# A change to a kernel

A Trainium2 kernel in raw Bass. Each change is traced through the code before it is run; then its result is given, and at the end why.

## The inputs

The reference program's inputs, by name, type and shape:

~~~text
L0_attn_x: float32 [32, 256, 128]
L0_attn_wq: float32 [128, 1024]
L0_attn_wk_down: float32 [128, 64]
L0_attn_wv_down: float32 [128, 64]
L0_attn_wk_up: float32 [32, 128]
L0_attn_wv_up: float32 [32, 128]
L0_attn_wo: float32 [1024, 128]
L0_ffn_switch_w: float32 [128, 8]
L0_ffn_switch_b: float32 [8]
L0_ffn_w1: float32 [8, 128, 512]
L0_ffn_b1: float32 [8, 512]
L0_ffn_w2: float32 [8, 512, 128]
L0_ffn_b2: float32 [8, 128]
L1_attn_w_qkv: float32 [384, 128]
L1_attn_w_out: float32 [128, 128]
L1_attn_b_out: float32 [128]
L1_ffn_w_gate: int32 [384, 128]
L1_ffn_w_up: int32 [384, 128]
L1_ffn_w_down: int32 [128, 384]
L2_attn_ln_gamma: float32 [128]
L2_attn_ln_beta: float32 [128]
L2_attn_W_in: float32 [128, 512]
L2_attn_b_in: float32 [512]
L2_attn_conv_w: float32 [256, 3]
L2_attn_conv_b: float32 [256]
L2_attn_W_delta: float32 [256, 256]
L2_attn_b_delta: float32 [256]
L2_attn_W_out: float32 [256, 128]
L2_attn_b_out: float32 [128]
L2_ffn_W1: float32 [8, 512, 128]
L2_ffn_b1: float32 [8, 512]
L2_ffn_W2: float32 [8, 128, 512]
L2_ffn_b2: float32 [8, 128]
L3_attn_w_in: float32 [256, 128]
L3_attn_b_in: float32 [256]
L3_attn_w_a: float32 [128, 1, 32]
L3_attn_b_a: float32 [128]
L3_attn_w_b: float32 [128, 1, 32]
L3_attn_b_b: float32 [128]
L3_attn_w_out: float32 [128, 256]
L3_attn_b_out: float32 [128]
L3_ffn_wqkv: float32 [2, 128, 1536]
L3_ffn_q_scale: float32 [2, 64]
L3_ffn_k_scale: float32 [2, 64]
L3_ffn_wo: float32 [2, 512, 128]
L3_ffn_ln_g: float32 [2, 128]
L3_ffn_ln_b: float32 [2, 128]
L3_ffn_w1: float32 [2, 128, 682]
L3_ffn_b1: float32 [2, 682]
L3_ffn_w2: float32 [2, 341, 128]
L3_ffn_b2: float32 [2, 128]
~~~

## The kernel

This version passes the check below. Parts that the changes do not touch are left out, as marked.

~~~python
import itertools
from contextlib import ExitStack
import numpy as np
import concourse.bass as bass
from concourse import mybir
F32 = mybir.dt.float32
I32 = mybir.dt.int32
U32 = mybir.dt.uint32
BF16 = mybir.dt.bfloat16
ALU = mybir.AluOpType
ACT = mybir.ActivationFunctionType
AX = mybir.AxisListType
P = 128
B, T = 32, 256
N = B * T
C = 512
ROUNDS = N // (2 * C)
PAIRS = B // 2
EPS = 1e-5
NEG = -3.0e38
PRIME = 64
# ... lines 22 to 31 left out
class Step:
    def __init__(self, sem, by):
        self.sem, self.by, self.base, self.per = sem, by, by * PRIME, 0
        self.inc = (sem, by)
    def at(self, i, n=0):
        first = self.base + (n + 1) * self.by
        return (self.sem, i * (self.per * self.by) + first)
class Stage:
    def __init__(self, rounds, early=(), **per):
        self.rounds, self.early, self.per = rounds, early, per
    def __enter__(self):
        for name, per in self.per.items():
            STEPS[name].per = per
            STEPS[name].base += (name in self.early) * per * STEPS[name].by
    def __exit__(self, *_):
        for name, per in self.per.items():
            STEPS[name].base += self.rounds * per * STEPS[name].by
            STEPS[name].per = 0
STEPS = {}
NUMBER = []
COMPUTE = [
    "mean", "centered", "squared", "variance", "deviation", "logged", "scaled", "normed", "copied",
    "projected", "freed_act", "freed_dve", "scores", "masked", "rowmax", "exps", "turned", "turned_sb",
    "mixed", "rowsum", "widened", "attended", "table", "sumsq", "rnorm", "straight", "crossed", "rotated", "unit",
    "up", "act_a", "act_b", "gated", "down", "silu", "weighed", "added", "prep", "prep_sb",
    "m1", "m2", "m3", "m4", "v1", "v2", "v3", "v4", "v5", "v6", "v7", "v8", "v9", "a1", "a2", "a3",
    "a4", "g1", "g2", "g3", "g4", "g5", "t_add", "first",
# ... lines 59 to 64 stand in the diff
def cols(i, u, width, parts=2):
    return bass.ds(i * (parts * width) + u * width, width)
def build(nc, a, out):
    ctx = ExitStack()
    with ctx:
        def keep(name, shape, dt=F32):
            return ctx.enter_context(nc.sbuf_tensor(name, shape, dt))
        STEPS.clear()
        NUMBER.clear()
        for n in COMPUTE:
            STEPS[n] = Step(ctx.enter_context(nc.semaphore(n)), 1)
        for n in MOVES:
            STEPS[n] = Step(ctx.enter_context(nc.semaphore(n)), 16)
        for n in POOL_MOVES:
            STEPS[n] = Step(ctx.enter_context(nc.semaphore(n)), 16)
            STEPS[n].base = 0
        m = {
            "x": keep("x_res", [P, N]),
            "xn": keep("xn", [P, N + T]),
            "s": keep("s_branch", [P, N]),
            "ident": keep("ident", [P, P]),
            "mean": keep("mean_matrix", [P, P]),
# ... lines 87 to 91 left out
        ps = ctx.enter_context(nc.psum_tensor("banks", [P, 8, C], F32))
        start(nc, m, a)
        first_layer(nc, ps, m, a)
        layer_norm(nc, ps, m, m["x"], m["xn"])
        linear_attention(nc, ps, m, a)
        integer_ffn(nc, ps, m, a)
        layer_norm(nc, ps, m, m["x"], m["xn"])
        layer_norm(nc, ps, m, m["xn"], m["s"], (a["L2_attn_ln_gamma"], a["L2_attn_ln_beta"]))
        scan_mixer(nc, ps, m, a)
        grouped_ffn(nc, ps, m, a)
        layer_norm(nc, ps, m, m["x"], m["xn"])
        conv_mixer(nc, ps, m, a)
        for layer in range(DEPTH):
            local_attention(nc, ps, m, a, layer)
            with nc.sbuf_tensor(f"h_norm{layer}", [P, N], F32) as h:
                layer_norm(nc, ps, m, m["xn"], h, (a["L3_ffn_ln_g"][layer], a["L3_ffn_ln_b"][layer]), shifted=True)
                gelu_ffn(nc, ps, m, a, layer, h)
        finish(nc, m, out)
def on_chip(nc, mem):
    NUMBER.append(len(NUMBER))
    return lambda name, *shape, dt=F32: mem.enter_context(nc.sbuf_tensor(f"{name}_{NUMBER[-1]}", list(shape), dt))
def bank(ps, n, *shape):
    size = int(np.prod(shape))
    v = ps[:, n, 0:size]
    if len(shape) == 1:
        return v
    names = "abc"[:len(shape)]
    return v.rearrange(f"p ({' '.join(names)}) -> p {' '.join(names)}", **dict(zip(names[1:], shape[1:])))
def start(nc, m, a):
    S = STEPS
    with nc.Block() as block:
# ... lines 123 to 127 left out
        def _(pool):
# ... lines 129 to 135 left out
            pool.wait_ge(S["g1"].sem, PRIME + 2)
            pool.affine_select(out=m["ident"][:], in_=m["ident"][:], compare_op=ALU.not_equal, fill=1.0,
                               base=0, pattern=[[-1, P]], channel_multiplier=1)
            for qb in range(2):
                pool.affine_select(out=m["causal"][:, qb, :], in_=m["causal"][:, qb, :], compare_op=ALU.is_ge,
                                   fill=NEG, base=qb * P, pattern=[[-1, T]], channel_multiplier=1)
                last = pool.affine_select(out=m["band"][:, qb, :], in_=m["band"][:, qb, :], compare_op=ALU.is_ge,
                                          fill=NEG, base=qb * P, pattern=[[-1, T]], channel_multiplier=1)
            last.then_inc(S["g1"].sem, 1)
            pool.wait_ge(S["g1"].sem, PRIME + 3)
# ... lines 146 to 151 left out
    S = STEPS
# ... lines 153 to 162 left out
    S = STEPS
    R = ROUNDS
    with ExitStack() as mem:
        gate = on_chip(nc, mem)("gate", P, 2, C)
        with Stage(R, silu=2, weighed=2, added=2), nc.Block() as block:
# ... lines 168 to 173 left out
                        act.wait_ge(S["first"].sem, PRIME)
# ... lines 175 to 185 left out
                        sp.wait_ge(S["first"].sem, PRIME)
# ... lines 187 to 189 left out
    S = STEPS
# ... lines 191 to 195 left out
def layer_norm(nc, ps, m, src, dst, affine=None, shifted=False):
    S, W = STEPS, 4
    R = N // (W * C)
    with ExitStack() as mem:
        buf = on_chip(nc, mem)
# ... lines 201 to 209 left out
        with Stage(R, mean=W, centered=W, squared=W, variance=W, logged=W, deviation=W, scaled=W, normed=W,
                   copied=W), nc.Block() as block:
# ... lines 212 to 214 left out
                    pool.memset(hs[:], 0.0).then_inc(S["first"].sem, 1)
                    pool.wait_ge(S["first"].sem, S["first"].base + 1)
# ... lines 217 to 275 left out
def shift_in(pool, dst, src, i, u, width, free, parts=2, first=None):
    S = STEPS
    seqs = width // T
    pool.wait_ge(*free)
    pool.wait_ge(S["first"].sem, PRIME)
    for b in range(seqs):
        at = (i * (parts * width) + u * width if first is None else first) + b * T
        pool.tensor_copy(dst[0:64, b, :], src[0:64, bass.ds(at, T)])
        last = pool.tensor_copy(dst[64:128, b, 1:T], src[64:128, bass.ds(at, T - 1)])
# ... lines 285 to 300 left out
        buf = on_chip(nc, mem)
# ... lines 302 to 330 left out
def first_norm(nc, ps, m, a, r, w, rows, sorted_x):
    S, R = STEPS, ROUNDS * 2
    with ExitStack() as mem:
        buf = on_chip(nc, mem)
        xc, sq, sd = buf("ln_xc", P, 4, C), buf("ln_sq", P, 4, C), buf("ln_sd", P, 2, C)
        both, sb, zeros = buf("ident_switch", P, P + EXPERTS), buf("switch_b", P, EXPERTS), buf("zero_rows", P, 8, P)
# ... lines 337 to 342 left out
        def tokens(c):
            return slice(c * C, (c + 1) * C)
        def tile_bank(c, k):
            return 4 + 2 * (c % 2) + k // 2, (k % 2) * (P + EXPERTS)
        with Stage(R, mean=1, centered=1, squared=1, variance=1, logged=1, deviation=1, normed=1, turned=1, turned_sb=1,
# ... lines 348 to 351 left out
                pool.memset(zeros[:], 0.0).then_inc(S["g5"].sem, 1)
# ... lines 353 to 356 left out
                sp.wait_ge(S["g5"].sem, S["g5"].base + 1)
# ... lines 358 to 361 left out
            def _(pe):
                pe.wait_ge(S["g5"].sem, S["g5"].base + 1)
                for c in range(R + 4):
# ... lines 365 to 373 left out
                    if c >= 4:
                        pe.wait_ge(*S["normed"].at(c, -4))
                        pe.wait_ge(*S["v1"].at(c, -6))
                        for k in range(4):
                            b, at = tile_bank(c, k)
                            first = (c - 4) * C + k * P
# ... lines 380 to 417 left out
                        dve.tensor_tensor(m["xn"][:, tokens(c - 2)], xc[:, (c - 2) % 4], sd[:, c % 2], ALU.mult)\
# ... lines 419 to 421 left out
        with Stage(1, prep=1, prep_sb=1), nc.Block() as block:
# ... lines 423 to 439 left out
                dve.tensor_scalar(w["wq"][:].rearrange("p c l -> p (c l)"), ps[:, 0, 0:2 * P], float(P) ** -0.5, None,
                                  ALU.mult)
                dve.tensor_copy(w["wv"][:], bank(ps, 1, 2, P)).then_inc(*S["prep_sb"].inc)
def latent_attention(nc, ps, m, w, first_pair, pairs, move, weights):
    S = STEPS
    W = 3 * P
    with ExitStack() as mem:
        buf = on_chip(nc, mem)
        wq, wk, wv, wvd, hide, one = (w[n] for n in ("wq", "wk", "wv", "wvd", "hide", "one"))
        xf = buf("xf", P, 2, T)
# ... lines 450 to 515 left out
        with Stage(pairs, **names), Stage(1, moved0=TOK), nc.Block() as block:
# ... lines 517 to 563 left out
                            pool.tensor_copy(xf[:, u], m["xn"][:, at:at + T]).then_inc(*S["copied"].inc)
# ... lines 565 to 571 left out
            def _(act):
                act.preload_act_table_set("exp_and_others")
                def exps(i, j):
# ... lines 575 to 579 left out
                    for e in range(2):
                        head = 4 * c + 2 * s + e
                        for qb in range(2):
                            span = slice(qb * P, P + qb * T)
                            last = act.activation(pr[:, j % 2, e, span], ps[:, 2 * s + e, span], ACT.Exp,
                                                  bias=nm[:, s, qb, e:e + 1], accum_out=sums[:, u, qb, head:head + 1])
# ... lines 586 to 608 left out
                                act.wait_ge(S["first"].sem, PRIME)
# ... lines 610 to 649 left out
    S = STEPS
    E = EXPERTS
    with ExitStack() as mem:
        buf = on_chip(nc, mem)
# ... lines 654 to 656 left out
        before, ones = buf("before", P, P), buf("ones", P, E * TOK)
# ... lines 658 to 664 left out
        with Stage(1, v1=25, a1=1, m1=1), nc.Block() as block:
# ... lines 666 to 673 left out
                pool.memset(ones[:], 1.0).then_inc(S["g5"].sem, 1)
                pool.wait_ge(S["g5"].sem, S["g5"].base + 1)
                pool.tensor_copy(nums[:], ints[:])
                pool.affine_select(out=before[:], in_=before[:], compare_op=ALU.is_ge, fill=0.0, base=-1,
                                   pattern=[[1, P]], channel_multiplier=-1).then_inc(S["g5"].sem, 1)
            @block.tensor
            def _(pe):
                pe.wait_ge(S["g5"].sem, S["g5"].base + 2)
# ... lines 682 to 691 left out
                dve.wait_ge(S["g5"].sem, S["g5"].base + 2)
# ... lines 693 to 751 left out
def expert_tiles(nc, ps, m, r, up_w, down_w, bias2, sorted_x, sorted_y):
    S = STEPS
    R, LAG = TILES // 8, 2
    with ExitStack() as mem:
        buf = on_chip(nc, mem)
# ... lines 757 to 759 left out
        with Stage(R, made, turned=2, copied=2, up=8, gated=8, act_a=8, down=8, added=8, g1=8, g2=8, fetched0=1,
# ... lines 761 to 768 left out
                        sp.wait_ge(S["first"].sem, PRIME)
                        sp.dma_start(tile_rows(sorted_y, i * 8 + 4 * u, 4), ys[:, u]).then_inc(*S[f"stored{u}"].inc)
                        sp.wait_ge(*S["turned"].at(i, u - 1))
                        sp.wait_ge(S["first"].sem, PRIME)
# ... lines 773 to 785 left out
            def _(pe):
                pass_over(pe, "turned", 0, 1)
                turn(pe, -1, 1)
                with pe.Fori(0, R) as i:
                    for n in range(8 + LAG):
                        if n < 8:
                            pe.wait_ge(*S["g1"].at(i, n - 1))
                            if n % 4 == 0:
                                pe.wait_ge(*S["copied"].at(i, n // 4 - 1))
# ... lines 795 to 811 left out
            def _(pool):
                with pool.Fori(0, R) as i:
                    for n in range(8):
                        e = pool.value_load(r["tile"][0:1, bass.ds(i * 8 + n, 1)], min_val=0, max_val=EXPERTS - 1)
                        pool.wait_ge(*S["added"].at(i, n - 4))
                        pool.wait_ge(S["first"].sem, PRIME)
# ... lines 818 to 820 left out
            def take_w1(act, i, n):
# ... lines 822 to 824 left out
                act.wait_ge(S["first"].sem, PRIME)
# ... lines 826 to 837 left out
            def keep_turned(dve, i, event):
                dve.wait_ge(*S["turned"].at(i, event))
                dve.wait_ge(*S["up"].at(i, 3 if event else -1))
                dve.tensor_copy(xt[:, 1 - event], ps[:, 0]).then_inc(*S["copied"].inc)
            @block.vector
            def _(dve):
                pass_over(dve, "copied", 0, 1)
                dve.wait_ge(*S["turned"].at(-1, 1))
                dve.tensor_copy(xt[:, 0], ps[:, 0]).then_inc(*S["copied"].inc)
                with dve.Fori(0, R) as i:
                    for n in range(8 + LAG):
                        if n < 8:
                            dve.wait_ge(*S["up"].at(i, n))
                            dve.wait_ge(*S["down"].at(i, n - 4))
                            dve.tensor_tensor(hs[:, n % 4], bank(ps, 2 + n % 2, FT0, P),
                                              w1[:, n % 2, FF0:].unsqueeze(2).to_broadcast([P, FT0, P]), ALU.add)\
                                .then_inc(*S["gated"].inc)
                        d = n - LAG
                        if d >= 0:
# ... lines 857 to 859 left out
                            dve.tensor_tensor(ys[:, d // 4, d % 4], ps[:, 4 + d % 2, 0:P], w2[:, d % 4, FF0:], ALU.add)\
# ... lines 861 to 865 left out
def gate_tokens(nc, ps, m, r, got):
    S, R = STEPS, ROUNDS * 2
    with ExitStack() as mem:
        gate = on_chip(nc, mem)("gate", P, 2, C)
        with Stage(R, silu=1, turned=1, weighed=1, added=1), nc.Block() as block:
            @block.scalar
            def _(act):
                act.preload_act_table_set("silu_and_others")
                for c in range(R):
                    for k in range(4):
                        t = 4 * c + k
                        last = act.activation(got[:, t], got[:, t], ACT.Silu, scale=r["prob"][:, t:t + 1])
                    last.then_inc(*S["silu"].inc)
            @block.tensor
            def _(pe):
                for c in range(R):
                    pe.wait_ge(*S["silu"].at(c, 0))
                    pe.wait_ge(*S["weighed"].at(c, -4))
                    for k in range(4):
                        mm = pe.transpose(ps[:, c % 4, k * P:(k + 1) * P], got[:, 4 * c + k], m["ident"][:])
                    mm.then_inc(*S["turned"].inc)
            @block.vector
            def _(dve):
                for c in range(R + 1):
                    if c < R:
                        dve.wait_ge(*S["turned"].at(c, 0))
                        dve.wait_ge(*S["added"].at(c, -2))
                        dve.tensor_tensor(gate[:, c % 2], ps[:, c % 4], m["s"][:, c * C:(c + 1) * C], ALU.mult)\
                            .then_inc(*S["weighed"].inc)
                    if c >= 1:
                        x = m["x"][:, (c - 1) * C:c * C]
# ... lines 897 to 917 stand in the diff
                pool.affine_select(out=view, in_=view, compare_op=ALU.is_ge, fill=0.0, base=0,
                                   pattern=[[-HD1, P // HD1], [0, HD1]], channel_multiplier=1)\
                    .then_inc(S["g5"].sem, 1)
                pool.wait_ge(S["g5"].sem, S["g5"].base + 2)
# ... lines 922 to 1018 stand in the diff
    FT = HID1 // P
    with ExitStack() as mem:
        buf = on_chip(nc, mem)
        raw = buf("raw", P, 3, HID1, dt=I32)
        w = buf("w_deq", P, 3, HID1)
        sg, hd, gate = buf("silu_gate", P, 2, C), buf("hid1", P, 2, C), buf("gate", P, 2, C)
        load(nc, [(raw[:, 0], a["L1_ffn_w_gate"]), (raw[:, 1], a["L1_ffn_w_up"]),
                  (raw[:, 2].rearrange("p (f d) -> p f d", f=FT),
                   a["L1_ffn_w_down"].rearrange("(f p) d -> p f d", p=P))])
        with Stage(R, up=2 * FT, act_a=2 * FT, gated=2 * FT, m1=2 * FT, silu=2, weighed=2, added=2), nc.Block() as block:
            @block.tensor
            def _(pe):
                pe.wait_ge(S["g5"].sem, S["g5"].base + 2)
                with pe.Fori(0, R) as i:
                    for u in range(2):
                        for f in range(FT + 1):
                            h = FT * u + f
                            if f < FT:
                                pe.wait_ge(*S["gated"].at(i, h - 2))
                                for g in range(2):
                                    mm = pe.matmul(ps[:, 2 * (h % 2) + g, :], w[:, g, f * P:(f + 1) * P],
                                                   m["xn"][:, cols(i, u, C)], start=True, stop=True)
                                mm.then_inc(*S["up"].inc)
                            if f >= 1:
# ... lines 1043 to 1047 left out
                                mm.then_inc(*S["m1"].inc)
            @block.scalar
            def _(act):
                act.preload_act_table_set("silu_and_others")
                with act.Fori(0, R) as i:
                    for u in range(2):
# ... lines 1054 to 1057 left out
                        act.wait_ge(*S["m1"].at(i, FT * (u + 1) - 1))
# ... lines 1059 to 1061 left out
            def _(dve):
                dve.tensor_copy(w[:], raw[:]).then_inc(S["g5"].sem, 1)
                dve.wait_ge(S["g5"].sem, S["g5"].base + 1)
                dve.tensor_scalar(w[:], w[:], float(np.float32(1.0 / 127.0)), None, ALU.mult).then_inc(S["g5"].sem, 1)
                with dve.Fori(0, R) as i:
                    for u in range(2):
                        for h in range(FT * u, FT * (u + 1)):
                            dve.wait_ge(*S["act_a"].at(i, h))
                            dve.wait_ge(*S["m1"].at(i, h - 2))
# ... lines 1071 to 1075 left out
def scan_mixer(nc, ps, m, a):
    S, R = STEPS, 2 * ROUNDS
    IT = INNER // P
    E = T + 1
    with ExitStack() as mem:
        buf = on_chip(nc, mem)
        win, wdel, wout = buf("win2", P, 2 * INNER), buf("wdel", P, IT, INNER), buf("wout2", P, IT, P)
        bin_, cw, cb = buf("bin2", P, 2 * IT), buf("cw", P, IT, TAPS2), buf("cb", P, IT)
        bdel, bout = buf("bdel", P, IT), buf("bout2", P, 1)
# ... lines 1085 to 1098 left out
        def tokens(c):
            return slice(c * C, (c + 1) * C)
# ... lines 1101 to 1104 left out
        with Stage(1, prep=3, prep_sb=1, value_ps=R, high_ps=R, padded=R, tapped=R, convolved=R, value=2 * R, gate_ps=2 * R, gate=2 * R, delta_ps=2 * R, tanh=2 * R, delta=2 * R,
                   b_scan=2 * R, swept=2 * R, both=2 * R, fused=2 * R, o_ps=R, added=R), nc.Block() as block:
            @block.tensor
            def _(pe):
# ... lines 1109 to 1134 left out
                def project(c):
                    pe.wait_ge(*S["fused"].at(0, IT * c + 1))
                    pe.wait_ge(*S["added"].at(0, c - 2))
                    for n in range(IT):
                        mm = pe.matmul(ps[:, 6 + c % 2], wout[:, n], fu[:, c % 2, n], start=(n == 0), stop=(n == IT - 1))
                    mm.then_inc(*S["o_ps"].inc)
# ... lines 1141 to 1152 left out
            def _(act):
# ... lines 1154 to 1164 left out
                for c in range(R):
# ... lines 1166 to 1168 left out
                    act.activation(val[:, c % 2, 0], ps[:, 0], ACT.Silu, bias=conv_b[:, 0:1]).then_inc(*S["value"].inc)
# ... lines 1170 to 1187 left out
            def _(pool):
# ... lines 1189 to 1192 left out
                for c in range(R):
                    for q in range(IT):
# ... lines 1195 to 1197 left out
                        pool.tensor_scalar(dl[:, c % 2, q, :, 0:T], by_seq(th[:, c % 2, q]), 0.5, 0.5, ALU.mult, ALU.add)\
                            .then_inc(*S["delta"].inc)
            @block.vector
            def _(dve):
                rows = cwrow[:].rearrange("p (e k) -> p k e", k=TAPS2)[:, :, 0:P]
                first, second = m["ident"][:, 0:1], m["ident"][:, 1:2]
                dve.tensor_tensor(wtap[:], win[:, 0:P].unsqueeze(1).to_broadcast([P, TAPS2, P]), rows, ALU.mult)
                dve.tensor_scalar(wout[:], wout[:], -0.25, None, ALU.mult)
                dve.tensor_scalar(half_b[:, 0], bin_[:, IT:], 0.5, None, ALU.mult)
                dve.tensor_scalar(half_b[:, 1], bdel[:], 0.5, None, ALU.mult)
                dve.scalar_tensor_tensor(minus[:], first, -1.0, second, ALU.mult, ALU.subtract)
                dve.scalar_tensor_tensor(edge[:], rows[:, 1], first, rows[:, 0], ALU.mult, ALU.add)
                dve.tensor_tensor(tap2[:], bin_[:, 1:2], cw[:, 1, 2:3], ALU.mult)
                dve.tensor_reduce(conv_b[:], cw[:, 0], AX.X, ALU.add).then_inc(*S["prep"].inc)
                dve.wait_ge(*S["prep"].at(0, 0))
                dve.scalar_tensor_tensor(edge[:], edge[:], minus[:, 0:1], brow[:, 0:P], ALU.mult, ALU.mult)
                dve.tensor_tensor(tap2[:], tap2[:], cb[:, 1:2], ALU.add)
                dve.tensor_tensor(conv_b[:], conv_b[:], bin_[:, 0:1], ALU.mult).then_inc(*S["prep"].inc)
                dve.wait_ge(*S["prep"].at(0, 1))
                dve.tensor_tensor(conv_b[:], conv_b[:], cb[:, 0:1], ALU.add).then_inc(*S["prep"].inc)
                dve.wait_ge(*S["prep_sb"].at(0, 0))
                def out(c):
                    dve.wait_ge(*S["o_ps"].at(0, c))
                    dve.scalar_tensor_tensor(m["s"][:, tokens(c)], ps[:, 6 + c % 2], bout[:, 0:1], m["xn"][:, tokens(c)],
                                             ALU.add, ALU.add).then_inc(*S["added"].inc)
                def convolve(c):
                    done = cv[:, c % 2]
                    dve.wait_ge(*S["padded"].at(0, c))
                    dve.scalar_tensor_tensor(by_seq(done), vp[:, c % 2, :, 1:1 + T], cw[:, 1, 1:2], by_seq(done),
                                             ALU.mult, ALU.add).then_inc(*S["tapped"].inc)
                    dve.wait_ge(*S["tapped"].at(0, c))
                    dve.scalar_tensor_tensor(by_seq(done), vp[:, c % 2, :, 0:T], cw[:, 1, 0:1], by_seq(done),
                                             ALU.mult, ALU.add).then_inc(*S["convolved"].inc)
                convolve(0)
                for c in range(R):
                    for q in range(IT):
                        dve.wait_ge(*S["tanh"].at(0, IT * c + q))
# ... lines 1235 to 1244 stand in the diff
                        dve.wait_ge(*S["delta"].at(0, IT * c + q))
                        dve.tensor_tensor_scan(flat(sc[:, q, 0]), d, b, 0.0, ALU.mult, ALU.add)
                        dve.tensor_tensor_scan(flat(sc[:, q, 1])[:, ::-1], d[:, ::-1], b[:, ::-1], 0.0, ALU.mult, ALU.add)\
                            .then_inc(*S["swept"].inc)
                    for q in range(IT):
                        dve.wait_ge(*S["swept"].at(0, IT * c + q))
                        dve.tensor_tensor(sc[:, q, 0, :, 0:T], sc[:, q, 0, :, 0:T], sc[:, q, 1, :, 0:T], ALU.add)\
                            .then_inc(*S["both"].inc)
                    for q in range(IT):
                        dve.wait_ge(*S["both"].at(0, IT * c + q))
                        dve.wait_ge(*S["gate"].at(0, IT * c + q))
                        dve.wait_ge(*S["o_ps"].at(0, c - 2))
                        dve.scalar_tensor_tensor(by_seq(fu[:, c % 2, q]), by_seq(gt[:, c % 2, q]), 1.0, sc[:, q, 0, :, 0:T],
                                                 ALU.add, ALU.mult).then_inc(*S["fused"].inc)
                out(R - 1)
def grouped_ffn(nc, ps, m, a):
    S = STEPS
    R = GROUPS // 2
    IT = INTER // P
    with ExitStack() as mem:
        buf = on_chip(nc, mem)
# ... lines 1266 to 1268 left out
        gate = buf("gate", P, 2, C)
        with Stage(R, fetched0=4, fetched1=4, m1=2, v1=2, m2=4, silu=4, weighed=4, added=4), nc.Block() as block:
            @block.sync
            def _(sp):
                with sp.Fori(0, R) as i:
                    for u in range(2):
                        g = i * 2 + u
                        sp.wait_ge(*S["v1"].at(i, u - 2))
                        for dst, src in ((w1[:, u], a["L2_ffn_W1"][bass.ds(g, 1)].rearrange(
# ... lines 1278 to 1282 left out
                            sp.wait_ge(S["first"].sem, PRIME)
                            sp.dma_start(dst, src).then_inc(*S[f"fetched{u}"].inc)
            @block.tensor
            def _(pe):
                with pe.Fori(0, R) as i:
                    for u in range(2):
# ... lines 1289 to 1295 left out
                        mm.then_inc(*S["m1"].inc)
                    for u in range(2):
                        pe.wait_ge(*S["v1"].at(i, u))
                        for c in range(2):
                            k = 2 * u + c
                            pe.wait_ge(*S["silu"].at(i, k - 2))
                            pe.matmul(ps[:, 2 + k % 2, :], wc[:, u], m["xn"][:, bass.ds(i * (4 * C) + k * C, C)],
                                      start=True, stop=True).then_inc(*S["m2"].inc)
            @block.scalar
            def _(act):
                act.preload_act_table_set("silu_and_others")
                with act.Fori(0, R) as i:
                    for k in range(4):
                        act.wait_ge(*S["m2"].at(i, k))
# ... lines 1310 to 1313 left out
            def _(dve):
                with dve.Fori(0, R) as i:
                    for u in range(2):
                        dve.wait_ge(*S["m1"].at(i, u))
                        dve.wait_ge(*S["silu"].at(i, 2 * u + 1 - 4))
                        dve.tensor_tensor(bc[:, u:u + 1], ps[:, u, P:P + 1], b2[:, u:u + 1], ALU.add)
                        dve.tensor_copy(wc[:, u], ps[:, u, 0:P]).then_inc(*S["v1"].inc)
                    for k in range(4):
# ... lines 1322 to 1324 left out
                        dve.tensor_tensor(gate[:, k % 2], gate[:, k % 2], at, ALU.mult).then_inc(*S["weighed"].inc)
                        dve.wait_ge(*S["weighed"].at(i, k))
                        dve.tensor_tensor(x, x, gate[:, k % 2], ALU.add).then_inc(*S["added"].inc)
def conv_mixer(nc, ps, m, a):
    S = STEPS
    SEQS, K = 16, T // BLK
    R = B // SEQS
    ZS, OUTS = SEQS, SEQS // 2
    CS = C // (SEQS * K)
    SETS = BLK // CS
    with ExitStack() as mem:
        buf = on_chip(nc, mem)
# ... lines 1337 to 1339 left out
        win, wout = (m["causal"][:, q].rearrange("p (q e) -> p q e", q=2) for q in range(2))
# ... lines 1341 to 1345 left out
        with nc.Block() as block:
            @block.vector
            def _(dve):
                dve.memset(toep[:, 0], 0.0).then_inc(S["g5"].sem, 1)
            @block.gpsimd
            def _(pool):
                pool.memset(toep[:, 1], 0.0).then_inc(S["g5"].sem, 1)
# ... lines 1353 to 1356 left out
        W = 3 * BLK
# ... lines 1358 to 1366 left out
        with Stage(R, m1=ZS, a1=ZS, v1=ZS, m2=2 * SETS, v2=2 * SETS, a2=SETS, v3=SETS, v4=OUTS, m3=OUTS, a3=OUTS), \
# ... lines 1368 to 1406 left out
                        act.wait_ge(S["first"].sem, PRIME)
# ... lines 1408 to 1410 left out
            def _(dve):
# ... lines 1412 to 1418 left out
                def gate(i, g):
                    dve.wait_ge(*S["a2"].at(i, g))
                    for q in range(2):
                        last = dve.tensor_tensor(zt[:, q, g * CS:(g + 1) * CS],
# ... lines 1423 to 1426 left out
                with dve.Fori(0, R) as i:
# ... lines 1428 to 1439 left out
                    for k in range(OUTS):
                        dve.wait_ge(*S["m3"].at(i, k - 2))
                        for q in range(2):
                            seqs = zt[:, q, :, 2 * k:2 * k + 2]
                            last = dve.transpose(ob[:, k % 2, q].rearrange("p (b k t) -> p b k t", b=2, k=K),
# ... lines 1445 to 1447 left out
QT_AT, OUT_AT, Q_AT, KT_AT, K_AT, V_AT, OT_AT = range(7)
def local_attention(nc, ps, m, a, layer):
    S = STEPS
    QW = HEADS * DH
    R = TOK // 4
    with ExitStack() as mem:
        buf = on_chip(nc, mem)
# ... lines 1455 to 1461 left out
        va, vm = buf("v_tok", P, 4, QW), buf("v_mixed", P, QW)
# ... lines 1463 to 1486 left out
        def pe_scores(pe, i, k):
            tb, b0 = k % 2, 2 * (k % 2)
# ... lines 1489 to 1513 left out
        def pe_mix(pe, i, k, h):
            tb = k % 2
# ... lines 1516 to 1533 left out
        def pe_turn_qk(pe, i, k, j, name):
# ... lines 1535 to 1537 left out
            for c in range(4):
                first = (name == "kt") * QW + c * P
# ... lines 1540 to 1544 left out
        per.update(copied=2, v_mixed=2, g2=2, exps=8, turned=8, turned_sb=8, mixed=8)
        with Stage(R, **per), nc.Block() as block:
            @block.gpsimd
            def _(pool):
                pool.memset(hf[:], 0.0).then_inc(S["g5"].sem, 1)
                pool.wait_ge(S["g5"].sem, S["g5"].base + 2)
                for tb in range(2):
                    for w in range(2):
                        pool.tensor_tensor(tab[:, tb, 2 * w], rope[:, tb, 2 * w], qks[:, w], ALU.mult)
                        last = pool.tensor_tensor(
# ... lines 1555 to 1557 left out
                last.then_inc(S["g5"].sem, 1)
                pool.wait_ge(S["g5"].sem, S["g5"].base + 3)
                def slot(i, k):
# ... lines 1561 to 1570 left out
                    if here(i, k + 2):
                        heads = by_head(st[:, k % 2, QW:])
# ... lines 1573 to 1576 left out
                    if k % 2 == 0 and here(i, k + 4):
                        first = (i * 2 + k // 2 + 2) * T
# ... lines 1579 to 1582 left out
                    if here(i, k + 3):
# ... lines 1584 to 1587 left out
                        for w in range(2):
                            at = slice(w * QW, (w + 1) * QW)
                            last = pool.tensor_tensor(
# ... lines 1591 to 1632 left out
            def _(act):
                act.preload_act_table_set("natural_log_exp_and_others")
                def exps(i, k, h):
# ... lines 1636 to 1639 left out
                    for n in range(4):
                        head = 4 * h + n
                        c, par = divmod(head, 2)
                        last = act.activation(pr[:, k % 2, head], ps[:, 2 * (k % 2) + par, c * P:(c + 1) * P], ACT.Exp,
                                              scale=rn[:, k % 4, head:head + 1], bias=nm[:, k % 2, 4 * par + c:4 * par + c + 1],
# ... lines 1645 to 1691 left out
            def _(dve):
# ... lines 1693 to 1699 left out
                dve.wait_ge(S["g5"].sem, S["g5"].base + 3)
# ... lines 1701 to 1704 left out
                def slot(i, k):
# ... lines 1706 to 1726 left out
                    if here(i, k - 3):
                        xn = m["xn"][:, bass.ds((i * 4 + k - 3) * P, P)]
                        dve.wait_ge(*S["o_ps"].at(i, k - 3))
                        dve.wait_ge(S["first"].sem, PRIME)
# ... lines 1731 to 1736 left out
                        dve.tensor_scalar(ss[:], ss[:], 1e-24, None, ALU.max).then_inc(*S["v1"].inc)
# ... lines 1738 to 1745 left out
                    if here(i, k + 3):
# ... lines 1747 to 1750 left out
                        for w in range(2):
                            at = slice(w * QW, (w + 1) * QW)
                            last = dve.tensor_tensor(by_head(st[:, n, at]), by_head(qk[:, n, at]),
# ... lines 1754 to 1757 left out
def gelu_ffn(nc, ps, m, a, layer, h_in):
    S, R = STEPS, ROUNDS
    FT = 3
    with ExitStack() as mem:
        buf = on_chip(nc, mem)
# ... lines 1763 to 1766 left out
        with Stage(R, up=2 * FT, act_a=2 * FT, gated=2 * FT, m1=2 * FT, added=2), nc.Block() as block:
# ... lines 1768 to 1787 left out
            def _(act):
                act.preload_act_table_set("gelu_and_others")
                with act.Fori(0, R) as i:
                    for h in range(2 * FT):
                        act.wait_ge(*S["up"].at(i, h))
                        act.wait_ge(*S["gated"].at(i, h - 2))
                        act.activation(gg[:, h % 2], ps[:, 2 * (h % 2) + 1, :], ACT.Gelu,
                                       bias=b1[:, 1, h % FT:h % FT + 1]).then_inc(*S["act_a"].inc)
            @block.vector
            def _(dve):
                with dve.Fori(0, R) as i:
                    for u in range(2):
# ... lines 1800 to 1804 left out
                        xn = m["xn"][:, cols(i, u, C)]
# ... lines 1806 to 1808 left out
def rope_tables():
# ... lines 1810 to 1812 left out
    base = (half + 0.4 * DH) / (1.4 * DH)
    scale = base[None, :] ** ((t - T // 2) / float(WINDOW // 2))[:, None]
    freqs, scale = np.concatenate([freqs, freqs], -1), np.concatenate([scale, scale], -1)
# ... lines 1816 to 1854 left out
~~~

## The check

Each version is built for the chip and then run in the instruction-level simulator with its race detector on. The run must end, and the outputs must be finite and agree with the reference within bounds. A version can fail by a data race, a semaphore race, a deadlock, NaN or inf, wrong values, a read of memory that it has not written, or a refusal by the build. The simulator fills memory that was never written with NaN and refuses most reads of bytes that still belong to an earlier tile.

## Change 1, to the kernel above

~~~diff
--- before.py
+++ after.py
@@ -59,6 +59,8 @@
     "spread", "spread_sb", "q_ps", "q_sb", "k_ps", "k_sb", "v_ps", "v_sb", "o_ps", "o_sb",
     "v_mixed", "rawmax", "qt_ps", "qt_sb", "kt_ps", "kt_sb", "ot_ps", "ot_sb",
     "value_ps", "high_ps", "padded", "tapped", "convolved", "value", "gate_ps", "gate", "delta_ps", "tanh", "delta", "b_scan", "swept", "both", "fused",
+    "kv_ps", "k_exp", "k_relu", "q_exp", "q_relu", "k_phi", "q_phi", "heads_ps", "k_sum", "k_heads", "kv_heads", "num_ps",
+    "den_ps", "den", "z_inv",
 ]
 MOVES = ["loaded", "stored", "fetched0", "fetched1", "stored0", "stored1"]
 POOL_MOVES = ["moved0", "moved1"]
@@ -897,21 +899,31 @@
                         dve.wait_ge(*S["weighed"].at(c, -1))
                         dve.tensor_tensor(x, x, gate[:, (c - 1) % 2], ALU.add).then_inc(*S["added"].inc)
 def linear_attention(nc, ps, m, a):
-    S = STEPS
+    S, R = STEPS, 2 * ROUNDS
+    KV_AT, Q_AT, HEADS_AT, DEN_AT, OUT_AT = 0, 2, 3, 5, 6
     with ExitStack() as mem:
         buf = on_chip(nc, mem)
         wq, wout, bout, blocks = buf("wqkv1", P, 3 * P), buf("wout1", P, P), buf("bout1", P, 1), buf("blocks", P, P)
-        xf, ks, kx, kp = buf("xf", P, 2, T), buf("k_min", P, 2, 2, P), buf("k_exp", P, 2, 2, P), buf("k_phi", P, 2, 2, P)
-        va = buf("v_one", P, 2, 2, P + 1)
-        qs, qx, qp = buf("q_min", P, 2, T), buf("q_exp", P, 2, T), buf("q_phi", P, 2, T)
-        kv, kd = buf("kv_heads", P, 2, P), buf("k_heads", P, 2, P)
-        z, y = buf("z_inv", P, 2, T), buf("y1", P, 2, T)
+        ke, kr, kp = buf("k_exp", P, 2, 4, P), buf("k_relu", P, 2, 4, P), buf("k_phi", P, 2, 4, P)
+        qe, qr, qp = buf("q_exp", P, 2, C), buf("q_relu", P, 2, C), buf("q_phi", P, 2, C)
+        va = buf("v_one", P, 2, 4, P + 1)
+        kv, ksum, kd = buf("kv_heads", P, 2, 2, P), buf("k_sum", P, 2, 2), buf("k_heads", P, 2, 2, P)
+        z, y = buf("z_inv", P, 2, C), buf("y1", P, 2, C)
+        tiny = buf("tiny", P, 1)
         load(nc, [(wq[:], a["L1_attn_w_qkv"]), (wout[:], a["L1_attn_w_out"]), (bout[:], column(a["L1_attn_b_out"]))])
-        with Stage(PAIRS, copied=2, projected=2, m1=2, m2=2, m3=2, m4=2, v1=2, v2=2, v3=2, v4=2, v5=2, v6=2, v7=2,
-                   v8=2, a1=2, a2=2, a3=2, a4=2), nc.Block() as block:
+        def tokens(c):
+            return slice(c * C, (c + 1) * C)
+        def num_bank(c):
+            return 4 + 3 * (c % 2)
+        def heads_ps(b):
+            return ps[:, HEADS_AT, b * (P + 1):(b + 1) * (P + 1)]
+        with Stage(1, kv_ps=R, q_ps=R, k_exp=R, k_relu=R, v_sb=R, q_exp=R, q_relu=R, k_phi=R, q_phi=R, heads_ps=R,
+                   k_sum=R, k_heads=R, kv_heads=R, num_ps=R, den_ps=R, den=R, z_inv=R, weighed=R, o_ps=R,
+                   o_sb=R), nc.Block() as block:
             @block.gpsimd
             def _(pool):
                 pool.memset(va[:], 1.0)
+                pool.memset(tiny[:], 1e-6)
                 pool.memset(blocks[:], 1.0).then_inc(S["g5"].sem, 1)
                 pool.wait_ge(S["g5"].sem, S["g5"].base + 1)
                 view = blocks[:].rearrange("p (h d) -> p h d", d=HD1)
@@ -922,97 +934,130 @@
                 pool.affine_select(out=view, in_=view, compare_op=ALU.is_ge, fill=0.0, base=HD1 - 1,
                                    pattern=[[HD1, P // HD1], [0, HD1]], channel_multiplier=-1)\
                     .then_inc(S["g5"].sem, 1)
-                with pool.Fori(0, PAIRS) as i:
-                    for u in range(2):
-                        pool.wait_ge(*S["m1"].at(i, u - 2))
-                        pool.wait_ge(S["first"].sem, PRIME)
-                        pool.tensor_copy(xf[:, u], m["xn"][:, cols(i, u, T)]).then_inc(*S["copied"].inc)
             @block.tensor
             def _(pe):
-                with pe.Fori(0, PAIRS) as i:
-                    for u in range(2):
-                        pe.wait_ge(*S["copied"].at(i, u))
-                        pe.wait_ge(*S["v3"].at(i, u - 2))
-                        pe.wait_ge(*S["a2"].at(i, u - 2))
-                        for tb in range(2):
-                            mm = pe.matmul(ps[:, u, tb * 2 * P:(tb + 1) * 2 * P], xf[:, u, tb * P:(tb + 1) * P],
-                                           wq[:, P:3 * P], start=True, stop=True)
-                        mm.then_inc(*S["projected"].inc)
-                        pe.wait_ge(*S["v6"].at(i, u - 2))
-                        pe.wait_ge(*S["v8"].at(i, u - 2))
-                        pe.matmul(ps[:, 2 + u, 0:T], wq[:, 0:P], xf[:, u], start=True, stop=True)\
-                            .then_inc(*S["m1"].inc)
-                    for u in range(2):
-                        pe.wait_ge(*S["v3"].at(i, u))
-                        pe.wait_ge(*S["a2"].at(i, u))
-                        pe.wait_ge(*S["v5"].at(i, u - 2))
-                        for tb in range(2):
-                            mm = pe.matmul(ps[:, 4 + u, 0:P + 1], kp[:, u, tb], va[:, u, tb], start=(tb == 0),
-                                           stop=(tb == 1))
-                        mm.then_inc(*S["m2"].inc)
-                    for u in range(2):
-                        pe.wait_ge(*S["v6"].at(i, u))
-                        pe.wait_ge(*S["v5"].at(i, u))
-                        pe.wait_ge(*S["v8"].at(i, u - 2))
-                        pe.wait_ge(*S["a4"].at(i, u - 2))
-                        pe.matmul(ps[:, 6 + u, 0:T], kv[:, u], qp[:, u], start=True, stop=True)
-                        pe.matmul(ps[:, 6 + u, T:2 * T], kd[:, u], qp[:, u], start=True, stop=True)\
-                            .then_inc(*S["m3"].inc)
-                    for u in range(2):
-                        pe.wait_ge(*S["v8"].at(i, u))
-                        pe.matmul(ps[:, 6 + u, 0:T], wout[:], y[:, u], start=True, stop=True)\
-                            .then_inc(*S["m4"].inc)
+                def sum_heads(c):
+                    pe.wait_ge(*S["k_phi"].at(0, c))
+                    pe.wait_ge(*S["v_sb"].at(0, c))
+                    pe.wait_ge(*S["kv_heads"].at(0, c - 1))
+                    pe.wait_ge(*S["k_sum"].at(0, c - 1))
+                    for b in range(2):
+                        for t in range(2):
+                            mm = pe.matmul(heads_ps(b), kp[:, c % 2, 2 * b + t], va[:, c % 2, 2 * b + t], start=(t == 0),
+                                           stop=(t == 1))
+                    mm.then_inc(*S["heads_ps"].inc)
+                def project(c):
+                    pe.wait_ge(*S["weighed"].at(0, c))
+                    pe.wait_ge(*S["o_sb"].at(0, c - 1))
+                    pe.matmul(ps[:, OUT_AT], wout[:], y[:, c % 2], start=True, stop=True).then_inc(*S["o_ps"].inc)
+                def key_value(c):
+                    pe.wait_ge(*S["k_relu"].at(0, c - 1))
+                    pe.wait_ge(*S["v_sb"].at(0, c - 1))
+                    for t in range(4):
+                        mm = pe.matmul(ps[:, KV_AT + t // 2, t % 2 * 2 * P:(t % 2 + 1) * 2 * P],
+                                       m["xn"][:, c * C + t * P:c * C + (t + 1) * P], wq[:, P:3 * P], start=True, stop=True)
+                    mm.then_inc(*S["kv_ps"].inc)
+                def query(c):
+                    pe.wait_ge(*S["q_relu"].at(0, c - 1))
+                    pe.matmul(ps[:, Q_AT], wq[:, 0:P], m["xn"][:, tokens(c)], start=True, stop=True).then_inc(*S["q_ps"].inc)
+                def attend(c):
+                    pe.wait_ge(*S["q_phi"].at(0, c))
+                    pe.wait_ge(*S["kv_heads"].at(0, c))
+                    pe.wait_ge(*S["weighed"].at(0, c - 2))
+                    for b in range(2):
+                        at = slice(b * T, (b + 1) * T)
+                        mm = pe.matmul(ps[:, num_bank(c), at], kv[:, c % 2, b], qp[:, c % 2, at], start=True, stop=True)
+                    mm.then_inc(*S["num_ps"].inc)
+                    pe.wait_ge(*S["k_heads"].at(0, c))
+                    pe.wait_ge(*S["den"].at(0, c - 1))
+                    for b in range(2):
+                        at = slice(b * T, (b + 1) * T)
+                        mm = pe.matmul(ps[:, DEN_AT, at], kd[:, c % 2, b], qp[:, c % 2, at], start=True, stop=True)
+                    mm.then_inc(*S["den_ps"].inc)
+                for c in range(R + 3):
+                    if 1 <= c < R + 1:
+                        sum_heads(c - 1)
+                    if 3 <= c:
+                        project(c - 3)
+                    if c < R:
+                        key_value(c)
+                        query(c)
+                    if 1 <= c < R + 1:
+                        attend(c - 1)
             @block.scalar
             def _(act):
                 act.preload_act_table_set("exp_and_others")
-                with act.Fori(0, PAIRS) as i:
-                    for u in range(2):
-                        act.wait_ge(*S["v1"].at(i, u))
-                        act.wait_ge(*S["v3"].at(i, u - 2))
-                        act.activation(kx[:, u], ks[:, u], ACT.Exp).then_inc(*S["a1"].inc)
-                        act.wait_ge(*S["v2"].at(i, u))
-                        act.wait_ge(*S["v6"].at(i, u - 2))
-                        act.activation(qx[:, u], qs[:, u], ACT.Exp).then_inc(*S["a3"].inc)
-                    for u in range(2):
-                        act.wait_ge(*S["m4"].at(i, u))
-                        act.wait_ge(S["first"].sem, PRIME)
-                        act.activation(m["s"][:, cols(i, u, T)], ps[:, 6 + u, 0:T], ACT.Identity, bias=bout[:, 0:1])\
-                            .then_inc(*S["a4"].inc)
+                act.wait_ge(S["g5"].sem, S["g5"].base + 3)
+                def heads(c):
+                    act.wait_ge(*S["heads_ps"].at(0, c))
+                    act.wait_ge(*S["k_heads"].at(0, c - 2))
+                    act.activation(ksum[:, c % 2], ps[:, HEADS_AT, 0:2 * (P + 1)].rearrange("p (b d) -> p b d", b=2)[:, :, P],
+                                   ACT.Copy).then_inc(*S["k_sum"].inc)
+                    act.wait_ge(*S["k_sum"].at(0, c))
+                    act.wait_ge(*S["den_ps"].at(0, c - 2))
+                    for b in range(2):
+                        last = act.activation(kd[:, c % 2, b], blocks[:], ACT.Copy, scale=ksum[:, c % 2, b:b + 1])
+                    last.then_inc(*S["k_heads"].inc)
+                def out(c):
+                    act.wait_ge(*S["o_ps"].at(0, c))
+                    act.activation(m["s"][:, tokens(c)], ps[:, OUT_AT], ACT.Identity, bias=bout[:, 0:1])\
+                        .then_inc(*S["o_sb"].inc)
+                def features(c):
+                    both = ps[:, KV_AT:KV_AT + 2].rearrange("p n (t w d) -> p n t w d", t=2, w=2)
+                    pair = "p (n t) d -> p n t d"
+                    act.wait_ge(*S["kv_ps"].at(0, c))
+                    act.wait_ge(*S["k_phi"].at(0, c - 2))
+                    act.activation(ke[:, c % 2].rearrange(pair, n=2), both[:, :, :, 0], ACT.Exp).then_inc(*S["k_exp"].inc)
+                    act.activation(kr[:, c % 2].rearrange(pair, n=2), both[:, :, :, 0], ACT.Relu).then_inc(*S["k_relu"].inc)
+                    act.wait_ge(*S["heads_ps"].at(0, c - 2))
+                    act.activation(va[:, c % 2, :, 0:P].rearrange(pair, n=2), both[:, :, :, 1], ACT.Copy)\
+                        .then_inc(*S["v_sb"].inc)
+                    act.wait_ge(*S["q_ps"].at(0, c))
+                    act.wait_ge(*S["q_phi"].at(0, c - 2))
+                    act.activation(qe[:, c % 2], ps[:, Q_AT], ACT.Exp).then_inc(*S["q_exp"].inc)
+                    act.activation(qr[:, c % 2], ps[:, Q_AT], ACT.Relu).then_inc(*S["q_relu"].inc)
+                def denominator(c):
+                    act.wait_ge(*S["den_ps"].at(0, c))
+                    act.wait_ge(*S["weighed"].at(0, c - 2))
+                    act.activation(z[:, c % 2], ps[:, DEN_AT], ACT.Identity, bias=tiny[:, 0:1]).then_inc(*S["den"].inc)
+                for c in range(R + 3):
+                    if 1 <= c < R + 1:
+                        heads(c - 1)
+                    if 3 <= c:
+                        out(c - 3)
+                    if c < R:
+                        features(c)
+                    if 1 <= c < R + 1:
+                        denominator(c - 1)
             @block.vector
             def _(dve):
                 dve.wait_ge(S["g5"].sem, S["g5"].base + 3)
-                with dve.Fori(0, PAIRS) as i:
-                    for u in range(2):
-                        k_ps = bank(ps, u, 2, 2, P)[:, :, 0]
-                        dve.wait_ge(*S["projected"].at(i, u))
-                        dve.tensor_scalar(ks[:, u], k_ps, 0.0, None, ALU.min).then_inc(*S["v1"].inc)
-                        dve.wait_ge(*S["m2"].at(i, u - 2))
-                        dve.tensor_copy(va[:, u, :, 0:P], bank(ps, u, 2, 2, P)[:, :, 1]).then_inc(*S["a2"].inc)
-                        dve.wait_ge(*S["m1"].at(i, u))
-                        dve.tensor_scalar(qs[:, u], ps[:, 2 + u, 0:T], 0.0, None, ALU.min).then_inc(*S["v2"].inc)
-                    for u in range(2):
-                        k_ps = bank(ps, u, 2, 2, P)[:, :, 0]
-                        dve.wait_ge(*S["a1"].at(i, u))
-                        dve.wait_ge(*S["m2"].at(i, u - 2))
-                        dve.scalar_tensor_tensor(kp[:, u], k_ps, 0.0, kx[:, u], ALU.max, ALU.add)\
-                            .then_inc(*S["v3"].inc)
-                        dve.wait_ge(*S["a3"].at(i, u))
-                        dve.wait_ge(*S["m3"].at(i, u - 2))
-                        dve.scalar_tensor_tensor(qp[:, u], ps[:, 2 + u, 0:T], 0.0, qx[:, u], ALU.max, ALU.add)\
-                            .then_inc(*S["v6"].inc)
-                    for u in range(2):
-                        dve.wait_ge(*S["m2"].at(i, u))
-                        dve.tensor_tensor(kv[:, u], ps[:, 4 + u, 0:P], blocks[:], ALU.mult)
-                        dve.tensor_scalar(kd[:, u], blocks[:], ps[:, 4 + u, P:P + 1], None, ALU.mult)\
-                            .then_inc(*S["v5"].inc)
-                    for u in range(2):
-                        dve.wait_ge(*S["m3"].at(i, u))
-                        dve.tensor_scalar(z[:, u], ps[:, 6 + u, T:2 * T], 1e-6, None, ALU.add).then_inc(*S["v4"].inc)
-                        dve.wait_ge(*S["v4"].at(i, u))
-                        dve.reciprocal(z[:, u], z[:, u]).then_inc(*S["v7"].inc)
-                        dve.wait_ge(*S["v7"].at(i, u))
-                        dve.wait_ge(*S["m4"].at(i, u - 2))
-                        dve.tensor_tensor(y[:, u], ps[:, 6 + u, 0:T], z[:, u], ALU.mult).then_inc(*S["v8"].inc)
+                for c in range(R + 2):
+                    if 1 <= c < R + 1:
+                        n = c - 1
+                        dve.wait_ge(*S["heads_ps"].at(0, n))
+                        dve.wait_ge(*S["num_ps"].at(0, n - 2))
+                        dve.tensor_tensor(kv[:, n % 2],
+                                          ps[:, HEADS_AT, 0:2 * (P + 1)].rearrange("p (b d) -> p b d", b=2)[:, :, 0:P],
+                                          blocks[:].unsqueeze(1).to_broadcast([P, 2, P]), ALU.mult)\
+                            .then_inc(*S["kv_heads"].inc)
+                    if 2 <= c:
+                        n = c - 2
+                        dve.wait_ge(*S["den"].at(0, n))
+                        dve.reciprocal(z[:, n % 2], z[:, n % 2]).then_inc(*S["z_inv"].inc)
+                        dve.wait_ge(*S["z_inv"].at(0, n))
+                        dve.wait_ge(*S["num_ps"].at(0, n))
+                        dve.wait_ge(*S["o_ps"].at(0, n - 2))
+                        dve.tensor_tensor(y[:, n % 2], ps[:, num_bank(n)], z[:, n % 2], ALU.mult).then_inc(*S["weighed"].inc)
+                    if c < R:
+                        dve.wait_ge(*S["k_relu"].at(0, c))
+                        dve.wait_ge(*S["heads_ps"].at(0, c - 2))
+                        dve.scalar_tensor_tensor(kp[:, c % 2], ke[:, c % 2], 1.0, kr[:, c % 2], ALU.min, ALU.add)\
+                            .then_inc(*S["k_phi"].inc)
+                        dve.wait_ge(*S["q_relu"].at(0, c))
+                        dve.wait_ge(*S["den_ps"].at(0, c - 2))
+                        dve.scalar_tensor_tensor(qp[:, c % 2], qe[:, c % 2], 1.0, qr[:, c % 2], ALU.min, ALU.add)\
+                            .then_inc(*S["q_phi"].inc)
         S["g5"].base += 3
 def integer_ffn(nc, ps, m, a):
     S, R = STEPS, ROUNDS
@@ -1235,10 +1280,10 @@
                         dve.scalar_tensor_tensor(bb[:, c % 2, q, :, 0:T], by_seq(th[:, c % 2, q]), 1.0,
                                                  by_seq(val[:, c % 2, q]), ALU.subtract, ALU.mult)\
                             .then_inc(*S["b_scan"].inc)
+                    if c + 1 < R:
+                        convolve(c + 1)
                     if c >= 1:
                         out(c - 1)
-                    if c + 1 < R:
-                        convolve(c + 1)
                     for q in range(IT):
                         d, b = flat(dl[:, c % 2, q]), flat(bb[:, c % 2, q])
                         dve.wait_ge(*S["b_scan"].at(0, IT * c + q))
~~~

### Trace

1. The diff, hunk by hunk.
 - COMPUTE gains 15 semaphore names, `kv_ps` to `z_inv`.
 - `linear_attention` setup: `R = 2 * ROUNDS`, bank constants 0, 2, 3, 5, 6 plus `num_bank` 4 or 7; buffers `ke kr kp qe qr qp va kv ksum kd z y tiny`; a new `Stage(1, ...)` with 20 names at R each.
 - Pool: the `xf` copy loop goes, and a `tiny` memset comes.
 - PE: `sum_heads`, `project`, `key_value`, `query`, `attend`, unrolled over `range(R + 3)`.
 - ACT: `heads`, `out`, `features`, `denominator`, over `range(R + 3)`.
 - DVE: `kv`, reciprocal and `y`, `kp`, `qp`, over `range(R + 2)`.
 - `scan_mixer`: `convolve(c + 1)` now precedes `out(c - 1)`.

2. Semaphores. The old compute list counts 96 names, so 111 now, plus 6 moves and 2 pool moves = 119, under the 256 that the Trainium skill gives per core. `q_ps`, `v_sb`, `o_ps`, `o_sb`, `weighed` already exist; the other 15 stage names are the 15 added. R = 16, since N = 8192 and C = 512. `at(0, n)` is base + n + 1, and exit adds 1*16. Each name has one increment per chunk in 16 chunks, including `k_exp` and `q_exp`, which nobody waits on. The bases stay true. The names dropped from the stage are no longer incremented here, so theirs stay true too.

3. Space. `ke kr kp qe qr qp z y` are 4096 bytes each, 32 KiB; `va` is 2*4*129*4 = 4128; `kv` and `kd` 2 KiB each; weights and `blocks` about 2.5 KiB. That is near 43 KiB over residents of which x, xn and s take about 97 KiB. The limit is far off.

4. Setup order. Pool runs `memset(va)`, `memset(tiny)`, `memset(blocks)` with +1, then two selects with +1 each. ACT and DVE both wait `S["g5"].base + 3`. Does PE see the ones column of `va`? `sum_heads` waits `v_sb`, which ACT raises after its g5 wait, and each Pool core reaches the later increments after its own share of the memsets. The final `S["g5"].base += 3` agrees with three increments.

5. Operands. `both` splits 512 columns as t=2, w=2, d=128; `both[:, :, :, 0]` is [P,2,2,128] and matches `ke[:, c % 2]` split from [P,4,128]. PE writes K and V of tile t at bank t//2, columns (t%2)*256. `heads_ps(b)` ends at 258 of 512 columns. `[:, :, P]` picks column 128 of each 129, giving [P,2], the shape of `ksum[:, c % 2]`. The scale operand `ksum[:, c % 2, b:b + 1]` is [P,1]. `blocks` is stretched to [P,2,P] beside one PSUM input, so the one-PSUM-input rule for VectorE holds. `exp_and_others` needs exp, relu, copy and identity, and the Trainium skill (ScalarE: Activation LUTs) lists exp and relu there and calls copy and identity filler of every set.

6. Arithmetic. Old: max(x,0) + exp(min(x,0)). New: min(exp(x),1) + relu(x), equal on both signs. Could exp overflow? It needs x above about 88 from normalized inputs; even then `ALU.min` with 1.0 would give 1, although the buffer would hold inf. Nothing printed suggests such sizes.

7. Accumulation in bank 3. Order is b=0 t=0 start, b=0 t=1, b=1 t=0 start, b=1 t=1. The second start clears the bits of the first group only after that group is finished; its data stays. Nothing is lost.

8. First trips. Trip 0: PE `key_value(0)`, `query(0)`; ACT `features(0)`; DVE `kp`, `qp` for 0. Trip 1: PE `sum_heads(0)` has k_phi(0), v_sb(0); then kv(1) needs k_relu(0), v_sb(0); `attend(0)` needs kv_heads(0), first on DVE in trip 1, and k_heads(0), first on ACT in trip 1. ACT `features(1)` needs kv_ps(1), issued before `attend(0)`. `denominator(0)` comes last and needs den_ps(0). No circle.

9. Middle trip c=4. PE: `sum_heads(3)` with k_sum(2), kv_heads(2) from trip 3; `project(1)` needs weighed(1), DVE trip 3, and o_sb(0), ACT trip 3; `attend(3)` needs weighed(1), den(2), the latter from ACT trip 3. ACT: `heads(3)` needs k_heads(1), den_ps(1); `out(1)` needs o_ps(1), issued just ahead by PE. DVE: kv(3) needs num_ps(1); `y` for 2 needs den(2), num_ps(2), o_ps(0); `qp(4)` needs den_ps(2), from `attend(2)` in PE trip 3. All lie behind.

10. Tail. c=16: `sum_heads(15)`, `attend(15)`, ACT `heads(15)`, `denominator(15)`. DVE c=17 gives weighed(15). PE and ACT c=18 give `project(15)`, `out(15)`. Every chunk is finished and no wait exceeds base + 16.

11. Slot reuse. `ke`,`kr`: ACT waits k_phi(c-2). `va`: heads_ps(c-2). `kp`: heads_ps(c-2). `qp`: den_ps(c-2), which follows both its matmul groups. `kv`: num_ps(n-2). `ksum`: k_heads(c-2). `kd`: den_ps(c-2). `z`: weighed(c-2). `y`: o_ps(n-2). The read of `ksum` after its write on ACT waits k_sum(c), and `z` on DVE waits z_inv(n).

12. PSUM reuse. Banks 0-1: k_relu(c-1), v_sb(c-1), all ACT readers; ACT's strict FIFO covers the exp before the relu. Bank 2: q_relu(c-1). Banks 4 and 7: weighed(c-2). Bank 5: den(c-1). Bank 6: o_sb(c-1). Bank 3: both kv_heads(c-1) and k_sum(c-1), so PE never writes beside a reader.

13. Do two readers meet in bank 3? ACT reads columns 128 and 257 after heads_ps(c); DVE reads the others after the same value. Neither waits for the other. The Trainium skill (PSUM) states that ScalarE-read with VectorE-read on one bank and quadrant raises PSUM_COLLISION on silicon. So this is a real chip hazard. Whether the simulator's detector counts two reads is not shown; both leave the bytes unchanged, so values cannot differ in a model without collisions. It stays open as the main risk.

14. Swap in `scan_mixer`. At trip c, `convolve(c + 1)` waits padded(c+1). Could that depend on added(c-1), now later? The printed user of `added` is `project`, with added(c-2): added(c-1) is asked by `project(c+1)`, which also needs fused(c+1), later than both. `project(c-1)` needs fused(c-1) and added(c-3), both earlier. The producer of `padded` is left out. `out` touches m["s"], bank 6 or 7 and xn, while `convolve` touches `cv` and `vp`; their data are disjoint.

15. Weighing. Counts, slots, shapes and trip orders close. The riskiest new access is the pair of reads in bank 3, closed against writes by `pe.wait_ge(*S["k_sum"].at(0, c - 1))` and its `kv_heads` neighbour, open only as read beside read. Second is the hidden producer of `padded`. The forecast is that the check is passed, with a bank conflict as the alternative.

Verdict before the run: it passes the check (chance of passing: 77 in 100).

### Result

The version failed with a data race.

~~~text
PsumBankConflict: PSUM bank conflict (core 0): DVE READ(banks) and the earlier Activation READ(banks) both use PSUM bank 3, partitions 0-31, and nothing orders them: the earlier instruction is Activation instruction #952 and engine DVE is only synchronized with Activation instructions through #951.
Prior Instruction I-5939 : ACT Activation wait:S[k_heads]>=63 out=[dt.float32@k_sum_11_set:[[4, 128], [1, 2]]] in=[dt.float32@banks_set+1664:[[4096, 128], [129, 2]], 0, 1, 0] func=ActivationFunctionType.Copy  update:S[k_sum]++1
Current Instruction I-6290 : DVE TensorTensor wait:S[num_ps]>=63 out=[dt.float32@kv_heads_11_set:[[512, 128], [1, 256]]] in=[dt.float32@banks_set+1536:[[4096, 128], [129, 2], [1, 128]], dt.float32@blocks_11_set:[[128, 128], [0, 2], [1, 128]]] op=AluOpType.mult  update:S[kv_heads]++1
~~~

## Trying a fix

Step 13 found this. Activation instruction #952 (`k_heads` >= 63, updating `k_sum`) and the DVE TensorTensor (`num_ps` >= 63, updating `kv_heads`) are chunk 0's two bank 3 reads. The repair must order them; a DVE wait on `k_sum` lets ACT's two-column read go first.

~~~diff
--- before.py
+++ after.py
@@ -1037,4 +1037,5 @@
                         n = c - 1
                         dve.wait_ge(*S["heads_ps"].at(0, n))
+                        dve.wait_ge(*S["k_sum"].at(0, n))
                         dve.wait_ge(*S["num_ps"].at(0, n - 2))
                         dve.tensor_tensor(kv[:, n % 2],
~~~

Each DVE read of bank 3 now follows ACT's read of the same chunk, and `sum_heads` already holds the next chunk's writes behind both. ACT's `heads(n)` needs only `heads_ps` for n and `k_heads` for n - 2, and earlier ACT work needs only earlier DVE trips, so no circle forms. Counts and space stay as they were. The remaining risk is a fault hidden later, mainly around the left-out producer of `padded` in `scan_mixer`. Chance of passing: 88 in 100.

The patched version passed the check.

The run confirms the cure: the added wait on `k_sum` orders the two bank 3 reads and no second fault showed; the patched version was not run on a chip. ACT's and DVE's bank 3 reads of one chunk can no longer overlap. The kept `heads_ps` wait is now implied by `k_sum`. The forecast's "needs only" holds for the `k_sum` read; `heads(n)` as a whole also waits for `k_sum` n and `den_ps` n - 2.

## Why change 1 failed

The rule comes from the message and agrees with the Trainium skill's PSUM page: two engines may not touch one PSUM bank and quadrant unordered, reads against reads included. Before the change, DVE made both reads of bank `4 + u`, for `kv` and for `kd`, so its own queue kept them apart. On a chip such reads can collide and return wrong data; whether these short ones overlap in time there was not tested.

The trace in hindsight. Step 13 found the exact pair and the missing wait and called it the main risk, but left it undecided: "Whether the simulator's detector counts two reads is not shown; both leave the bytes unchanged". That weighs only changed bytes. The check counts a data race as a failure whatever the values are, and the PSUM page names read against read as a collision. With `heads_ps` as the only shared producer, step 13 was enough to forecast a failure.

Step 15 then gave it too little weight. It ranked the pair as the riskiest new access, yet forecast a pass, although step 13 had left the hazard open in all 16 chunks. Step 13's remark that values cannot differ holds only in a model without collisions; on the chip, colliding reads mostly get wrong data.

The semaphore total of 119 and the 20 stage names in step 2, and the roughly 43 KiB of buffers in step 3, hold on recount. The swap in `scan_mixer` (step 14) is not blamed, and the patched version keeps it.

To carry over. When ScalarE and VectorE both access one PSUM bank in the same quadrant, check that a wait orders the two accesses; a shared wait on the matmul orders neither, and disjoint columns or read-only access do not help.
